# A change to a kernel

A Trainium2 kernel in raw Bass. Each change is traced through the code before it is run; then its result is given, and at the end why.

## The inputs

From the reference program:

~~~python
kernel_name = 'mk_xattn_ffn_d4_seqx_r8_81bec6'
~~~

The reference program's inputs, by name, type and shape:

~~~text
x: float32 [32, 128, 128]
ctx_1024: float32 [32, 128, 128]
fside_Bx16_0: float32 [32, 16]
mask_BxS2_if0: int32 [32, 128]
L0_xattn_w_q: float32 [128, 128]
L0_xattn_b_q: float32 [128]
L0_xattn_w_k: float32 [128, 128]
L0_xattn_b_k: float32 [128]
L0_xattn_w_v: float32 [128, 128]
L0_xattn_b_v: float32 [128]
L0_xattn_w_out: float32 [128, 128]
L0_xattn_b_out: float32 [128]
L0_ffn_w_freq_real: float32 [128, 128]
L0_ffn_w_freq_imag: float32 [128, 128]
L0_ffn_bias: float32 [128]
L1_xattn_Wk: float32 [128, 128]
L1_xattn_bk: float32 [128]
L1_xattn_Wv: float32 [128, 128]
L1_xattn_bv: float32 [128]
L1_xattn_Wq: float32 [128, 128]
L1_xattn_bq: float32 [128]
L1_xattn_Woff: float32 [80, 128]
L1_xattn_boff: float32 [80]
L1_xattn_Wo: float32 [128, 128]
L1_xattn_bo: float32 [128]
L1_ffn_gate_w: float32 [8, 128]
L1_ffn_w_up: float32 [8, 384, 128]
L1_ffn_w_down: float32 [8, 128, 192]
L1_ffn_sg_gate: float32 [192, 128]
L1_ffn_sg_up: float32 [192, 128]
L1_ffn_sg_down: float32 [128, 192]
L2_xattn_ln1_w: float32 [128]
L2_xattn_ln1_b: float32 [128]
L2_xattn_ln2_w: float32 [128]
L2_xattn_ln2_b: float32 [128]
L2_xattn_Wq: float32 [128, 1024]
L2_xattn_Wkv: float32 [128, 2048]
L2_xattn_Wout: float32 [1024, 128]
L2_ffn_router_w: float32 [128, 8]
L2_ffn_router_b: float32 [8]
L2_ffn_w1: float32 [8, 128, 1024]
L2_ffn_w2: float32 [8, 512, 128]
L3_xattn_Wq: float32 [128, 128]
L3_xattn_bq: float32 [128]
L3_xattn_Wk: float32 [128, 128]
L3_xattn_bk: float32 [128]
L3_ffn_gate_w: float32 [64, 128]
L3_ffn_gate_bias: float32 [64]
L3_ffn_Wg: float32 [64, 88, 128]
L3_ffn_Wu: float32 [64, 88, 128]
L3_ffn_Wd: float32 [64, 128, 88]
L3_ffn_Sg: float32 [176, 128]
L3_ffn_Su: float32 [176, 128]
L3_ffn_Sd: float32 [128, 176]
~~~

## The kernel

This version passes the check below. Parts that the changes do not touch are left out, as marked.

~~~python
from contextlib import ExitStack
import numpy as np
import concourse.bass as bass
from concourse import mybir
F32 = mybir.dt.float32
BF16 = mybir.dt.bfloat16
I32 = mybir.dt.int32
U16 = mybir.dt.uint16
U32 = mybir.dt.uint32
ALU = mybir.AluOpType
ACT = mybir.ActivationFunctionType
X = mybir.AxisListType.X
ds = bass.ds
P = 128
B = 32
GB = 4
G = B // GB
GT = GB * P
# ... lines 19 to 21 left out
H = 16
# ... lines 23 to 25 left out
    def __init__(self, sem, per, earlier=0):
        self.sem, self.per, self.credit = sem, per, per + 1 + earlier
    def at(self, g, n):
        return g * self.per + (self.credit + n)
# ... lines 30 to 47 left out
def more(g, b):
    return not isinstance(g, int) or g * GB + b < B
# ... lines 50 to 61 left out
    def take(self, n, dt=F32):
        words = n if dt == F32 else (n + 1) // 2
        assert self.used + words <= self.words, (self.used, words, self.words)
        at = self.words - self.used - words if self.from_end else self.used
        v = self.tensor[:, at:at + words]
        self.used += words
        return v if dt == F32 else v.bitcast(dt)
class Core:
    def __init__(self, nc, ctx, dram):
# ... lines 71 to 76 left out
        self.ln_rstd_done = self.counter("ln_rstd_done", 1)
        self.ln_xn_done = self.counter("ln_xn", GB)
        self.ln_turned = self.counter("ln_turned", 2)
        self.ln_copied = self.counter("ln_copied", 2)
# ... lines 81 to 84 left out
    def counter(self, name, per):
        s = Counter(self.sem(name), per)
        self.credits.append(s)
        return s
# ... lines 89 to 100 left out
def layernorm(core, src, start, dst_t, t_scale=None, t_bias=None, taken=False, twice=False, buffers=None):
# ... lines 102 to 163 left out
    def act(a):
        with a.Fori(0, G) as g:
            for half in range(2):
                a.wait_ge(turned.sem, turned.at(g, half + 1))
                out = dst_t[:, ds(g * GT + half * 2 * P, 2 * P)]
# ... lines 169 to 176 left out
def stage_attention0(core, arena, start):
# ... lines 178 to 184 left out
    kT = arena.take(GT)
    qm = [arena.take(GT) for _ in range(GB)]
# ... lines 187 to 191 left out
    nm2 = [arena.take(P, BF16) for _ in range(2)]
    nmT = [arena.take(P, BF16) for _ in range(2)]
    pT = [arena.take(GT) for _ in range(2 * QUADS)]
# ... lines 195 to 238 left out
    def dve(v):
# ... lines 240 to 254 left out
        def split_max(g, b, c):
# ... lines 256 to 258 left out
            parts = nm2[b % 2].rearrange("p (j s h) -> p j s h", s=2, h=H)
            every = n.unsqueeze(1).to_broadcast([P, 4, H])
            c.link(nc.vector.tensor_copy(parts[:, :, 0, :], every))
            nc.vector.tensor_tensor(parts[:, :, 1, :], every, parts[:, :, 0, :], ALU.subtract).then_inc(nms.sem, 1)
# ... lines 263 to 421 left out
def stage_fourier_ffn(core, arena, start):
# ... lines 423 to 428 left out
    xT = arena.take(GT)
# ... lines 430 to 432 left out
    ct = core.counter("f0_ct", 2)
    yd = core.counter("f0_yd", 2)
    xd = core.counter("f0_xd", 2)
    def load(s):
        s.dma_start(w, d["f0_w"]).then_inc(w_in, 16)
    def pool(p):
        fns["pool"](p)
        p.wait_ge(*ln_done)
        with p.Fori(0, G) as g:
            for half in range(2):
                p.wait_ge(yd.sem, yd.at(g, half - 1))
                nc.gpsimd.tensor_copy(xT[:, half * 2 * P:(half + 1) * 2 * P],
                                      xnT[:, ds(g * GT + half * 2 * P, 2 * P)]).then_inc(ct.sem, 1)
    def pe(t):
        fns["pe"](t)
        t.wait_ge(w_in, 16)
        nc.tensor.matmul(bank[4][:, 0:P], wr, cos, start=True, stop=False)
        nc.tensor.matmul(bank[4][:, 0:P], wi, sin, start=False, stop=True)
        nc.tensor.matmul(bank[4][:, P:2 * P], wi, cos, start=True, stop=False)
        nc.tensor.matmul(bank[4][:, P:2 * P], wr, msin, start=False, stop=True).then_inc(pre, 1)
        t.wait_ge(prec, 1)
        nc.tensor.matmul(bank[5][:, 0:P], ab[:, 0:P], cos, start=True, stop=False)
        nc.tensor.matmul(bank[5][:, 0:P], ab[:, P:2 * P], msin, start=False, stop=True).then_inc(pre, 1)
        t.wait_ge(prec, 2)
        with t.Fori(0, G) as g:
            for half in range(2):
                t.wait_ge(ct.sem, ct.at(g, half + 1))
                t.wait_ge(xd.sem, xd.at(g, half - 1))
                for b in range(2):
                    out = bank[2 + half][:, b * P:(b + 1) * P]
                    nc.tensor.matmul(out, xT[:, (half * 2 + b) * P:(half * 2 + b + 1) * P], m, start=True, stop=False)
                    ins = nc.tensor.matmul(out, core.ones_row, core.bias["ffn0"], start=False, stop=True)
                ins.then_inc(yd.sem, 1)
    def act(a):
        fns["act"](a)
        a.wait_ge(pre, 1)
        nc.scalar.activation(ab, bank[4][:, 0:2 * P], ACT.Copy).then_inc(prec, 1)
        a.wait_ge(pre, 2)
        nc.scalar.activation(m, bank[5][:, 0:P], ACT.Copy, scale=1.0 / P).then_inc(prec, 1)
    def dve(v):
        fns["dve"](v)
        with v.Fori(0, G) as g:
            for half in range(2):
                v.wait_ge(yd.sem, yd.at(g, half + 1))
                xs = x[:, ds(g * GT + half * 2 * P, 2 * P)]
                nc.vector.tensor_tensor(xs, xs, bank[2 + half][:, 0:2 * P], ALU.add).then_inc(xd.sem, 1)
                v.wait_ge(xd.sem, xd.at(g, half + 1))
                for b in (2 * half, 2 * half + 1):
                    take_stats(core, g * GB + b)
    return dict(load=load, pool=pool, dve=dve, pe=pe, act=act), [(xd.sem, xd.at(G, 0))]
def run_lagged(step, eng, chain=None, links=0):
    c = lambda g: (Chain(eng, chain, g, links),) if chain else ()
    with eng.Fori(0, G - 2) as g:
        cs = c(g)
        for b in range(2, GB + 2):
            step(g, b, *cs)
        assert not chain or cs[0].n == links + chain.per, (cs[0].n, links, chain.per)
    cs = c(G - 2)
    for b in range(2, 2 * GB + 2):
        step(G - 2, b, *cs)
def stage_attention1(core, arena, start):
    nc, d, bank = core.nc, core.dram, core.bank
    x, xnT, ctxT = core.x, core.xnT, core.ctxT
    NK, DH = 5, P // H
    R = H * NK
    OCTS = R // 8
    NO = GB * OCTS
    MOST = P - 16
    PIECE = H * P
    OWN = 4
    SCALE = 0.5 / DH ** 0.5
    w = arena.take(P + R + 2 * P + P)
    wq, woff, wkv, wo = w[:, 0:P], w[:, P:P + R], w[:, P + R:3 * P + R], w[:, 3 * P + R:4 * P + R]
    vecs = arena.take(2 + R)
    bq, token, ref = vecs[:, 0:1], vecs[:, 1:2], vecs[:, 2:2 + R]
    mask_i = arena.take(B)
    om, ones, slen, rslen = arena.take(B), arena.take(P), arena.take(B), arena.take(B)
    qpT, qn = arena.take(GT), arena.take(GT)
    cT = arena.take(GT)
    t_, n_, m_, ix, i0, dx = (arena.take(GB * R) for _ in range(6))
    w01 = arena.take(GB * R * 2)
# ... lines 514 to 520 stand in the diff
    mxs, sm = arena.take(H), arena.take(H)
    gv = [arena.take(2 * R * DH) for _ in range(2)]
    pv = arena.take(2 * R * DH)
    cxT = arena.take(P)
    places = nc.dram_tensor("a1_places", (GB, R, P), BF16, kind="Internal").ap()
    sampled = [bank[0], bank[1], bank[4], bank[5]]
    q_bank, rows_bank = bank[3], bank[2].bitcast(BF16)
    w_in, set_, pre = core.sem("a1_w_in"), core.sem("a1_set"), core.sem("a1_pre")
    lens = core.sem("a1_lens")
    fns, ln_done = layernorm(core, x, start, dst_t=xnT, taken=True)
    qpj = core.counter("a1_qpj", 1)
    qpc = core.counter("a1_qpc", 1)
    qtn = core.counter("a1_qtn", 2)
    qnc = core.counter("a1_qnc", 2)
    off = core.counter("a1_off", 1)
    offr = core.counter("a1_offr", 1)
    idx = core.counter("a1_idx", 1)
    rtt = core.counter("a1_rtt", GB)
    rtc = core.counter("a1_rtc", GB)
    ct = core.shared_counter("att_ct", GB, G)
    kvp = core.shared_counter("att_pj", GB, G)
# ... lines 542 to 548 stand in the diff
    hot = core.shared_counter("att_ex", GB * OWN, G)
    sq = core.counter("a1_sq", GB * 2 * (NK - OWN))
    hota = core.counter("a1_hota", GB * (NK - OWN))
    gat = core.shared_counter("att_av", NO, G)
    kp = core.shared_counter("att_nat", GB * NK, G)
    gc = core.shared_counter("att_mx", GB * NK, G)
    scd = core.shared_counter("att_nms", GB, G)
    exd = core.shared_counter("att_nmt", GB, G)
    pwd = core.shared_counter("att_qm_p", GB, G)
    awd = core.shared_counter("att_nmc", GB, G)
    vpd = core.shared_counter("att_aon", GB, G)
    cxt = core.shared_counter("att_aoc", GB, G)
    cxc = core.counter("a1_cxc", GB)
    yd = core.shared_counter("att_yd", GB, G)
# ... lines 563 to 569 stand in the diff
        s.dma_start(mask_i.bitcast(I32), d["a1_maskT"]).then_inc(w_in, 16)
    def pool(p):
        for sem, n in start:
            p.wait_ge(sem, n)
        nc.gpsimd.memset(ones, 1.0).then_inc(set_, 1)
        for t in kvs:
            nc.gpsimd.memset(t, 0.0).then_inc(kzero, 1)
        fns["pool"](p)
        def turn_in(g, b):
            p.wait_ge(kvp.sem, kvp.at(g, b - GB + 1))
            at = b % GB * P
            nc.gpsimd.tensor_copy(cT[:, at:at + P], ctxT[:, ds((g * GB + b) * P, P)]).then_inc(ct.sem, 1)
        def split_kv(g, b):
            k4 = parts(b)
            p.wait_ge(kvl.sem, kvl.at(g, 2 * b + 1))
            nc.gpsimd.tensor_tensor(k4[:, 2, 0], kvr, k4[:, 1, 0], ALU.subtract).then_inc(kvl.sem, 1)
        def sample_weights(g, b):
            p.wait_ge(pwd.sem, pwd.at(g, b + 1))
            at = b % GB * 2 * R
            nc.gpsimd.tensor_tensor(aw.rearrange("p (k i h) -> p k i h", i=2, h=H),
                                    w01[:, at:at + 2 * R].rearrange("p (k i h) -> p k i h", i=2, h=H),
                                    pw.rearrange("p (k h) -> p k h", h=H).unsqueeze(2).to_broadcast([P, NK, 2, H]),
                                    ALU.mult).then_inc(awd.sem, 1)
        def weigh_values(g, b):
            p.wait_ge(awd.sem, awd.at(g, b + 1))
            p.wait_ge(gc.sem, gc.at(g, (b + 1) * NK))
            p.wait_ge(cxt.sem, cxt.at(g, b))
            nc.gpsimd.tensor_tensor(pv.rearrange("p (r e) -> p r e", e=DH),
# ... lines 598 to 622 stand in the diff
            s.wait_ge(stored.sem, stored.at(g, 16 * (b + 1)))
            for k in range(NK):
                s.wait_ge(gat.sem, gat.at(g, (b - 2) * OCTS + 2 * (k + 1)))
                s.dma_start(hots[b % 2][:, k * PIECE:(k + 1) * PIECE],
# ... lines 627 to 638 stand in the diff
        for n in range(2, B):
            step(n // GB, n % GB)
    def pe(t):
        fns["pe"](t)
        t.wait_ge(w_in, 48)
        t.wait_ge(set_, 1)
        t.wait_ge(pre, 1)
        nc.tensor.matmul(bank[7][:, 0:B], ones, om, start=True, stop=True).then_inc(lens, 1)
        t.wait_ge(lens, 2)
        t.wait_ge(*ln_done)
        def project_q(g, b):
            t.wait_ge(qnc.sem, qnc.at(g, (b - 2) // 2 + 1))
            nc.tensor.matmul(q_bank, wq, xnT[:, ds((g * GB + b) * P, GT)], start=True, stop=True).then_inc(qpj.sem, 1)
        def offsets(g, b):
            t.wait_ge(qpc.sem, qpc.at(g, b // GB + 1))
            for i in range(GB):
                out = q_bank[:, i * R:(i + 1) * R]
                nc.tensor.matmul(out, qpT[:, i * P:(i + 1) * P], woff, start=True, stop=False)
                ins = nc.tensor.matmul(out, core.ones_row, core.bias["a1_off"], start=False, stop=True)
            ins.then_inc(off.sem, 1)
        def turn_q(g, b):
            t.wait_ge(qpc.sem, qpc.at(g, b // GB + 1))
            t.wait_ge(offr.sem, offr.at(g, b // GB + 1))
            for i in (b % GB, b % GB + 1):
                ins = nc.tensor.transpose(q_bank[:, i * P:(i + 1) * P], qpT[:, i * P:(i + 1) * P], core.ident)
            ins.then_inc(qtn.sem, 1)
        def project_kv(g, b):
            t.wait_ge(ct.sem, ct.at(g, b + 1))
            t.wait_ge(kvd.sem, kvd.at(g, b))
            out, at = bank[6][:, 0:2 * P], b % GB * P
            nc.tensor.matmul(out, cT[:, at:at + P], wkv, start=True, stop=False)
            nc.tensor.matmul(out, core.ones_row, core.bias["a1_kv"], start=False, stop=True).then_inc(kvp.sem, 1)
        def turn_rows(g, b):
            t.wait_ge(idx.sem, idx.at(g, b // GB + 1))
            t.wait_ge(rtc.sem, rtc.at(g, b))
            nc.tensor.transpose(rows_bank[0:R, b % 2 * P:(b % 2 + 1) * P], rows[:, b % GB * R:(b % GB + 1) * R],
                                core.ident_b).then_inc(rtt.sem, 1)
        def sample(g, n):
# ... lines 677 to 683 stand in the diff
                if k < OWN:
# ... lines 685 to 691 stand in the diff
                for s in range(3):
                    ins = nc.tensor.matmul(sampled[c % 4][:, h * 4 * DH:(h + 1) * 4 * DH],
                                           hots[b % 2][:, at:at + P],
                                           k5[:, s, :, :, h * DH:(h + 1) * DH], start=s == 0, stop=s == 2)
            ins.then_inc(gat.sem, 1)
        def sum_ctx(g, b):
            t.wait_ge(vpd.sem, vpd.at(g, b + 1))
            t.wait_ge(cxc.sem, cxc.at(g, b))
            t.wait_ge(xd.sem, xd.at(g, b))
            for r in range(2 * NK):
                ins = nc.tensor.matmul(bank[7][:, 0:P], pv[:, r * P:(r + 1) * P], core.ident,
                                       start=r == 0, stop=r == 2 * NK - 1)
            ins.then_inc(cxt.sem, 1)
        def project_out(g, b):
            t.wait_ge(cxc.sem, cxc.at(g, b + 1))
            nc.tensor.matmul(bank[7][:, P:2 * P], cxT, wo, start=True, stop=False)
            nc.tensor.matmul(bank[7][:, P:2 * P], core.ones_row, core.bias["a1_out"], start=False, stop=True) \
                .then_inc(yd.sem, 1)
        def step(g, b):
            if not more(g, b):
                sum_ctx(g, b - 2)
                project_out(g, b - 2)
# ... lines 714 to 721 stand in the diff
                    project_out(g, b - 2)
                if m == 4 and b % 2 == 0 and more(g, b + 2):
                    turn_q(g, b + 2)
                if m == 5 and more(g, b + 2):
                    turn_rows(g, b + 2)
                if m == 6 and b % GB == 0 and more(g, b + 4):
                    project_q(g, b + 4)
                if m == 8 and b % GB == 0 and more(g, b + 4):
                    offsets(g, b + 4)
# ... lines 731 to 736 stand in the diff
        step(0, 0)
        step(0, 1)
        run_lagged(step, t)
# ... lines 740 to 746 stand in the diff
        def copy_qn(g, b):
            a.wait_ge(qtn.sem, qtn.at(g, b // 2 + 1))
            a.wait_ge(kp.sem, kp.at(g, (b - 2) * NK))
            at = slice(b % GB * P, (b % GB + 2) * P)
            nc.scalar.activation(qn[:, at], q_bank[:, at], ACT.Copy).then_inc(qnc.sem, 1)
        def copy_rows(g, b):
            a.wait_ge(rtt.sem, rtt.at(g, b + 1))
            a.wait_ge(stored.sem, stored.at(g, 16 * (b - 1)))
            nc.scalar.activation(rT[b % 2][0:R], rows_bank[0:R, b % 2 * P:(b % 2 + 1) * P], ACT.Copy) \
# ... lines 756 to 762 stand in the diff
            nc.scalar.activation(parts(b)[:, 1, 0], kvr, ACT.Copy).then_inc(kvl.sem, 1)
        def halves(b, k, half):
            at = k * PIECE + half * (PIECE // 2)
            return hots[b % 2][:, at:at + PIECE // 2]
        def squares(g, b, k, half):
            if half == 0:
                a.wait_ge(landed[b % 2][k].sem, landed[b % 2][k].at(g, 16 * (b // 2 + 1)))
            nc.scalar.activation(halves(b, k, half), halves(b, k, half), ACT.Square, bias=token, scale=-1.0) \
                .then_inc(sq.sem, 1)
        def hits(g, b, k, half):
            a.wait_ge(sq.sem, sq.at(g, 2 * (b * (NK - OWN) + k - OWN) + half + 1))
            ins = nc.scalar.activation(halves(b, k, half), halves(b, k, half), ACT.Relu, bias=ones[:, 0:1], scale=-1.0)
            if half == 1:
                ins.then_inc(hota.sem, 1)
        def copy_values(g, b, k):
            c = b * NK + k
            a.wait_ge(kp.sem, kp.at(g, c + 1))
            a.wait_ge(vpd.sem, vpd.at(g, b - 1))
            nc.scalar.activation(gv[b % 2][:, k * 2 * P:(k + 1) * 2 * P].rearrange("p (i h e) -> p i h e", i=2, h=H),
                                 sampled[c % 4].rearrange("p (h i v e) -> p i h v e", h=H, i=2, v=2)[:, :, :, 1, :],
                                 ACT.Copy).then_inc(gc.sem, 1)
        def exps(g, b):
            a.wait_ge(scd.sem, scd.at(g, b + 1))
            nc.scalar.activation(ee, sc, ACT.Exp, scale=SCALE).then_inc(exd.sem, 1)
        def copy_ctx(g, b):
            a.wait_ge(cxt.sem, cxt.at(g, b + 1))
            a.wait_ge(yd.sem, yd.at(g, b))
            nc.scalar.activation(cxT, bank[7][:, 0:P], ACT.Copy).then_inc(cxc.sem, 1)
        def step(g, b):
            if b and more(g, b - 1):
                copy_values(g, b - 1, NK - 1)
            if b >= 2:
                copy_ctx(g, b - 2)
            if b and more(g, b - 1):
# ... lines 797 to 810 stand in the diff
            if more(g, b + 2):
                copy_rows(g, b + 2)
            copy_values(g, b, 2)
            if more(g, b + 1):
                hits(g, b + 1, NK - 1, 0)
            if b % GB == 0 and more(g, b + 4):
                copy_q(g, b + 4)
            copy_values(g, b, 3)
            if more(g, b + 1):
                hits(g, b + 1, NK - 1, 1)
        a.wait_ge(set_, 1)
# ... lines 822 to 827 stand in the diff
        for half in range(2):
            squares(0, 0, NK - 1, half)
        for half in range(2):
            hits(0, 0, NK - 1, half)
        step(0, 0)
        step(0, 1)
        run_lagged(step, a)
    def dve(v):
        fns["dve"](v)
        v.wait_ge(w_in, 48)
        v.wait_ge(set_, 1)
        nc.vector.tensor_scalar(om, mask_i.bitcast(I32), -1.0, 1.0, ALU.mult, ALU.add).then_inc(pre, 1)
        v.wait_ge(lens, 1)
        nc.vector.tensor_scalar(slen, bank[7][:, 0:B], -1.0, None, ALU.add).then_inc(lens, 1)
        v.wait_ge(lens, 2)
        nc.vector.reciprocal(rslen, slen).then_inc(lens, 1)
        v.wait_ge(lens, 3)
        v3 = lambda a: a.rearrange("p (b r) -> p b r", b=GB)
        w4 = w01.rearrange("p (b i h) -> p b i h", i=2, h=H)
        by_head = lambda a: a.rearrange("p (b h) -> p b h", h=H)
        def spread(row, g, b):
            return row[:, ds(g * GB + b, GB)].unsqueeze(2).to_broadcast([P, GB, R])
        def wrap_turns(g, b, c):
            v.wait_ge(off.sem, off.at(g, b // GB + 1))
            nc.vector.tensor_tensor(v3(t_), v3(q_bank[:, 0:GB * R]),
                                    ref.unsqueeze(1).to_broadcast([P, GB, R]), ALU.add).then_inc(offr.sem, 1)
            v.wait_ge(offr.sem, offr.at(g, b // GB + 1))
            c.link(nc.vector.tensor_tensor(t_, t_, token.to_broadcast([P, GB * R]), ALU.add))
            c.link(nc.vector.tensor_tensor(v3(n_), v3(t_), spread(rslen, g, b), ALU.mult))
            c.link(nc.vector.tensor_scalar(n_, n_, -0.5, MAGIC, ALU.add, ALU.add))
        def wrap_rest(g, b, c):
            sl = spread(slen, g, b)
            c.link(nc.vector.scalar_tensor_tensor(v3(n_), v3(n_), MAGIC, sl, ALU.subtract, ALU.mult))
            c.link(nc.vector.tensor_tensor(t_, t_, n_, ALU.subtract))
            c.link(nc.vector.scalar_tensor_tensor(v3(m_), v3(t_), 0.0, sl, ALU.is_lt, ALU.mult))
            c.link(nc.vector.tensor_tensor(t_, t_, m_, ALU.add))
        def wrap_last(g, b, c):
            sl = spread(slen, g, b)
            c.link(nc.vector.tensor_tensor(v3(m_), v3(t_), sl, ALU.is_ge))
            c.link(nc.vector.tensor_tensor(v3(m_), v3(m_), sl, ALU.mult))
            c.link(nc.vector.tensor_tensor(t_, t_, m_, ALU.subtract))
        def cells(g, b, c):
            c.link(nc.vector.tensor_scalar(ix, t_, P / (P - 1.0), -0.5, ALU.mult, ALU.add))
            c.link(nc.vector.tensor_scalar(i0, ix, -0.5, MAGIC, ALU.add, ALU.add))
            c.link(nc.vector.tensor_scalar(i0, i0, MAGIC, None, ALU.subtract))
            c.link(nc.vector.tensor_tensor(dx, ix, i0, ALU.subtract))
        def place_rows(g, b):
            v.wait_ge(rtt.sem, rtt.at(g, b))
            nc.vector.tensor_scalar(rows, i0, 0.0, None, ALU.max).then_inc(idx.sem, 1)
        def cell_weights(g, b, c):
            v.wait_ge(awd.sem, awd.at(g, b))
            nc.vector.scalar_tensor_tensor(w4[:, :, 1], by_head(i0), 0.0, by_head(dx), ALU.is_ge, ALU.mult)
            c.link(nc.vector.tensor_scalar(t_, dx, -2.0, 1.0, ALU.mult, ALU.add))
            c.link(nc.vector.scalar_tensor_tensor(n_, i0, 0.0, t_, ALU.is_ge, ALU.mult))
            c.link(nc.vector.tensor_tensor(w4[:, :, 0], by_head(n_), by_head(dx), ALU.add))
        def rest_part(g, b):
            v.wait_ge(kvh.sem, kvh.at(g, b + 1))
            v.wait_ge(kvl.sem, kvl.at(g, 2 * b))
            nc.vector.tensor_tensor(kvr, bank[6][:, 0:2 * P], parts(b)[:, 0, 0], ALU.subtract).then_inc(kvd.sem, 1)
        def onehot(g, b, k):
            v.wait_ge(landed[b % 2][k].sem, landed[b % 2][k].at(g, 16 * (b // 2 + 1)))
            piece = hots[b % 2][:, k * PIECE:(k + 1) * PIECE]
            nc.vector.tensor_scalar(piece, piece, token, None, ALU.is_equal).then_inc(hot.sem, 1)
        def key_products(g, b, k):
            c = b * NK + k
            v.wait_ge(gat.sem, gat.at(g, b * OCTS + 2 * (k + 1)))
            if k == 0:
                v.wait_ge(qnc.sem, qnc.at(g, b // 2 + 1))
            g4 = sampled[c % 4].rearrange("p (h i v e) -> p i h v e", h=H, i=2, v=2)[:, :, :, 0, :]
            q4 = qn[:, b % GB * P:(b % GB + 1) * P].rearrange("p (h e) -> p h e", h=H)
            nc.vector.tensor_tensor(prod[:, k * 2 * P:(k + 1) * 2 * P].rearrange("p (i h e) -> p i h e", i=2, h=H), g4,
                                    q4.unsqueeze(1).to_broadcast([P, 2, H, DH]), ALU.mult).then_inc(kp.sem, 1)
        def scores(g, b, ch):
            at = b % GB * 2 * R
            v.wait_ge(kp.sem, kp.at(g, (b + 1) * NK))
            ch.link(nc.vector.tensor_reduce(s2, prod.rearrange("p (r e) -> p r e", e=DH), X, ALU.add))
            ch.link(nc.vector.tensor_tensor(s2, s2, w01[:, at:at + 2 * R], ALU.mult))
            s4 = s2.rearrange("p (k i h) -> p k i h", i=2, h=H)
            s3 = by_head(sc)
            ch.link(nc.vector.tensor_tensor(s3, s4[:, :, 0], s4[:, :, 1], ALU.add))
            ch.link(nc.vector.tensor_reduce(mxs, sc.rearrange("p (k h) -> p h k", h=H), X, ALU.max))
            nc.vector.tensor_tensor(s3, s3, mxs.unsqueeze(1).to_broadcast([P, NK, H]), ALU.subtract) \
                .then_inc(scd.sem, 1)
        def weights(g, b, ch):
            v.wait_ge(exd.sem, exd.at(g, b + 1))
            ch.link(nc.vector.tensor_reduce(sm, ee.rearrange("p (k h) -> p h k", h=H), X, ALU.add))
            ch.link(nc.vector.reciprocal(sm, sm))
            v.wait_ge(awd.sem, awd.at(g, b))
            nc.vector.scalar_tensor_tensor(by_head(pw), by_head(ee), 0.5, sm.unsqueeze(1).to_broadcast([P, NK, H]),
                                           ALU.mult, ALU.mult).then_inc(pwd.sem, 1)
        def update(g, b):
            v.wait_ge(yd.sem, yd.at(g, b + 1))
            xs = x[:, ds((g * GB + b) * P, P)]
            nc.vector.tensor_tensor(xs, xs, bank[7][:, P:2 * P], ALU.add).then_inc(xd.sem, 1)
        def step(g, b, c):
            if b and more(g, b - 1):
                key_products(g, b - 1, NK - 1)
                scores(g, b - 1, c)
            if not more(g, b):
                if more(g, b - 1):
                    weights(g, b - 1, c)
# ... lines 929 to 936 stand in the diff
            if b % GB == 2 and more(g, b + 2):
                place_rows(g, b + 2)
            if b >= 2:
                update(g, b - 2)
            for k in range(1, NK):
                if k < NK - 1:
                    key_products(g, b, k)
                if k < OWN and more(g, b + 1):
                    onehot(g, b + 1, k)
                if k == 1 and b % GB == 1 and more(g, b + 3):
                    wrap_rest(g, b + 3, c)
                if k == 2 and b % GB == 1 and more(g, b + 3):
                    wrap_last(g, b + 3, c)
                if k == 3 and b % GB == 1 and more(g, b + 3):
                    cells(g, b + 3, c)
            if b % GB == 0:
                cell_weights(g, b, c)
            if b % GB == 0 and more(g, b + 4):
                wrap_turns(g, b + 4, c)
# ... lines 956 to 961 stand in the diff
        place_rows(0, 0)
        for k in range(OWN):
            onehot(0, 0, k)
        step(0, 0, c)
        step(0, 1, c)
        run_lagged(step, v, chain, c.n)
    return dict(load=load, sp=sp, pool=pool, dve=dve, pe=pe, act=act), [(xd.sem, xd.at(G, 0))]
def stage_attention2(core, arena, start):
    nc, d, bank = core.nc, core.dram, core.bank
    x, xnT = core.x, core.xnT
    DH = 64
    TILES = H * DH // P
    SCALE = DH ** -0.5
    w = arena.take(4 * TILES * P)
    wq, wk, wv, wo = (w[:, i * TILES * P:(i + 1) * TILES * P] for i in range(4))
    lnp = arena.take(4)
    shift = arena.take(B * TILES)
    nat_buf, gain, cnT = arena.take(B * P), arena.take(B * TILES), arena.take(B * P)
    qT = arena.take(TILES * GT)
    kT = arena.take(TILES * GT)
    cT = arena.take(GT)
    v_rows = arena.take(GB * H * DH)
    nm, total, share = (arena.take(2 * H) for _ in range(3))
    probs = [arena.take(H * P) for _ in range(2)]
    pT = [[arena.take(GT) for _ in range(2)] for _ in range(2)]
    aoT = arena.take(H * DH)
    nat_bank, turned_bank, proj_bank = (bank[0], bank[6]), (bank[2], bank[3]), (bank[1], bank[5])
    Q0, K0, Q1, K1 = range(4)
    def columns(t, b):
        return slice(t * GT + b % GB * P, t * GT + (b % GB + 1) * P)
    def heads(b, half, part):
        at = b % 2 * H + half * 8 + part * 4
        return slice(at, at + 4)
    def probs_of(b, half, part):
        at = (half * 2 + part) * GT
        return probs[b % 2][:, at:at + GT]
    w_in, ctx_in, gain_set = (core.sem(f"a2_{n}") for n in ("w_in", "ctx_in", "gain_set"))
    ln_x, x_done = layernorm(core, x, start, dst_t=xnT, t_scale=lnp[:, 2:3], t_bias=lnp[:, 3:4], taken=True, twice=True)
    ln_ctx, ctx_done = layernorm(core, nat_buf, [(ctx_in, 16), (w_in, 48)] + start, dst_t=cnT,
                                 t_scale=lnp[:, 0:1], t_bias=lnp[:, 1:2],
                                 buffers=(qT[:, 0:6 * B], qT[:, 6 * B:10 * B], qT[:, 10 * B:11 * B]))
    pj = core.shared_counter("att_pj", 4 * GB, G)
    vp = core.shared_counter("att_proj", 2 * GB, G)
    qd = core.shared_counter("att_qd", 2 * GB, G)
    kc = core.shared_counter("att_kvc", 2 * GB, G)
    vc = core.shared_counter("att_qkv", 2 * GB, G)
    ct = core.shared_counter("att_ct", GB, G)
    nat = core.shared_counter("att_nat", 2 * GB, G)
    mx = core.shared_counter("att_mx", 2 * GB, G)
    ex = core.shared_counter("att_ex", 2 * GB, G)
    inv = core.shared_counter("att_nms", 2 * GB, G)
    norm = core.shared_counter("att_nmt", 2 * GB, G)
    tp = core.shared_counter("att_st", 4 * GB, G)
    pc = core.shared_counter("att_nmc", 4 * GB, G)
    av = core.shared_counter("att_av", 2 * GB, G)
    aon = core.shared_counter("att_aon", 2 * GB, G)
    yd = core.shared_counter("att_yd", GB, G)
    xd = core.shared_counter("att_xd", GB, G)
    def load(s):
        s.dma_start(w, d["a2_w"]).then_inc(w_in, 16)
        s.dma_start(lnp, d["a2_ln"]).then_inc(w_in, 16)
        s.dma_start(shift, d["a2_shift"]).then_inc(w_in, 16)
        s.dma_start(nat_buf, d["ctx"]).then_inc(ctx_in, 16)
    def pool(p):
        for f in (ln_x, ln_ctx):
            f["pool"](p)
        p.wait_ge(*ctx_done)
        def turn_in(g, b):
            p.wait_ge(vp.sem, vp.at(g, 2 * (b - GB + 1)))
            nc.gpsimd.tensor_copy(cT[:, b % GB * P:(b % GB + 1) * P], cnT[:, ds((g * GB + b) * P, P)]).then_inc(ct.sem, 1)
        def normalise(g, b, half):
            p.wait_ge(inv.sem, inv.at(g, 2 * b + half + 1))
            rows3 = probs[b % 2][:, half * 2 * GT:(half + 1) * 2 * GT].rearrange("p (h k) -> p h k", k=P)
            at = b % 2 * H + half * 8
            nc.gpsimd.tensor_tensor(rows3, rows3, share[:, at:at + 8].unsqueeze(2).to_broadcast([P, 8, P]),
                                    ALU.mult).then_inc(norm.sem, 1)
        def step(g, b):
            normalise(g, b, 1)
            if more(g, b + 2):
                turn_in(g, b + 2)
            if more(g, b + 1):
                normalise(g, b + 1, 0)
        turn_in(0, 0)
        turn_in(0, 1)
# ... lines 1046 to 1048 left out
    def dve(v):
# ... lines 1050 to 1059 left out
        def scale_q(g, b, half):
            v.wait_ge(pj.sem, pj.at(g, 4 * b + (Q1 if half else Q0) + 1))
            for i in range(4):
                t = half * 4 + i
                col = (g * GB + b) * TILES + t
                at = t * GT + b % GB * P
# ... lines 1066 to 1113 left out
    def pe(t):
# ... lines 1115 to 1152 left out
        def project_v(g, b, half, queries):
# ... lines 1154 to 1158 left out
            nc.tensor.matmul(proj_bank[half], cT[:, b % GB * P:(b % GB + 1) * P], wv[:, half * GT:(half + 1) * GT],
# ... lines 1160 to 1208 left out
    def act(a):
# ... lines 1210 to 1216 left out
        def copy_v(g, b, half):
            a.wait_ge(vp.sem, vp.at(g, 2 * b + half + 1))
            at = b % GB * H * DH + half * GT
            nc.scalar.activation(v_rows[:, at:at + GT], proj_bank[half], ACT.Copy).then_inc(vc.sem, 1)
# ... lines 1221 to 1231 left out
        def copy_out(g, b, half):
            a.wait_ge(av.sem, av.at(g, 2 * b + half + 1))
            a.wait_ge(yd.sem, yd.at(g, b))
            nc.scalar.activation(aoT[:, half * GT:(half + 1) * GT], bank[4], ACT.Copy).then_inc(aon.sem, 1)
# ... lines 1236 to 1262 left out
def attention3(core, arena, start):
# ... lines 1264 to 1268 left out
    qT, kT, pT = arena.take(GT), arena.take(GT), arena.take(GT)
# ... lines 1270 to 1290 left out
        for sem, n in start:
# ... lines 1292 to 1300 left out
    def pe_scores(t, g):
        t.wait_ge(pc.sem, pc.at(g, 0))
        nc.tensor.matmul(bank[0], w[:, 0:P], xnT[:, ds(g * GT, GT)], start=True, stop=True).then_inc(pj.sem, 1)
        nc.tensor.matmul(bank[1], w[:, P:2 * P], ctxT[:, ds(g * GT, GT)], start=True, stop=True) \
# ... lines 1305 to 1339 left out
    def act_values(a, g):
        a.wait_ge(nmt.sem, nmt.at(g, 1))
        nc.scalar.activation(nmT, bank[3].bitcast(BF16)[:, 0:GT], ACT.Copy).then_inc(nmc.sem, 1)
# ... lines 1343 to 1369 left out
class Router:
    def __init__(self, core, arena, tag, experts, links, steps, group):
        self.group = group
        self.core, self.e, self.steps = core, experts, steps
# ... lines 1374 to 1382 left out
        self.asked = core.counter(f"{tag}_asked", steps)
        self.answered = core.counter(f"{tag}_answered", steps)
        self.chain = core.counter(f"{tag}_chain", links)
# ... lines 1386 to 1505 left out
def stage_experts(tag, make_router, experts, top_k, shared, width, rows, quads, router_bias=None, before=None, group=GB):
# ... lines 1507 to 1521 left out
    def stage(core, arena, start):
# ... lines 1523 to 1541 left out
        scratch = arena.take(n_bufs * GT)
        bufs = [scratch[:, i * GT:(i + 1) * GT] for i in range(n_bufs)]
# ... lines 1544 to 1549 left out
        index = [arena.take(KH).bitcast(U32) for _ in range(2)]
        total, n_tiles, ends, starts, rest = (arena.take(experts) for _ in range(5))
# ... lines 1552 to 1556 left out
        y_index = [arena.take(4).bitcast(U32) for _ in range(quads)]
        y_weight = [arena.take(4) for _ in range(quads)]
# ... lines 1559 to 1614 left out
        slots = [xnT[:, i * GT:(i + 1) * GT] for i in range(8)]
# ... lines 1616 to 1728 left out
        def pe(t):
# ... lines 1730 to 1732 left out
            def shared_part(g, u):
                for k in range(2):
# ... lines 1735 to 1737 left out
                    nc.tensor.matmul(bank[u % 2 * 2 + k][0:rows, :], up[:, col:col + rows],
                                     xnT[:, ds(g * GT, GT)], start=True, stop=True).then_inc(ud.sem, 1)
# ... lines 1740 to 1868 left out
        def act(a):
# ... lines 1870 to 1917 left out
            def silu(g, u):
                a.wait_ge(gu.sem, gu.at(g, u + 1))
                a.wait_ge(hn.sem, hn.at(g, u - 1))
                gate, _, out = unit_views(u, sgs[u % 2])
# ... lines 1922 to 1953 left out
        def dve(v):
# ... lines 1955 to 1993 left out
            def add_shared(g, e):
                v.wait_ge(yd.sem, yd.at(g, e + 1))
                v.wait_ge(xd.sem, xd.at(g, e))
                xs_ = x[:, ds(g * GT, GT)]
# ... lines 1998 to 2099 left out
            def hidden(g, u):
# ... lines 2101 to 2103 left out
                _, upper, sg_ = unit_views(u, sgs[u % 2])
                _, _, out = unit_views(u, hs[u % 2])
# ... lines 2106 to 2118 left out
            with v.Fori(0, G // 2) as g:
                c = Chain(v, mixing, g)
                for i in range(4):
                    v.wait_ge(ga[i].sem, ga[i].at(g, 16))
                    xs_ = x[:, ds((4 * g + i) * (2 * P), 2 * P)].rearrange("p (s d) -> p s d", s=2)
                    parts = gathered[i].rearrange("p (s w) -> p s w", s=2)
# ... lines 2125 to 2127 left out
                    while width_ > P:
                        width_ //= 2
                        c.link(nc.vector.tensor_tensor(parts[:, :, 0:width_], parts[:, :, 0:width_],
                                                       parts[:, :, width_:2 * width_], ALU.add))
                    nc.vector.tensor_tensor(xs_, xs_, parts[:, :, 0:P], ALU.add).then_inc(mixed.sem, 1)
# ... lines 2133 to 2142 left out
def build(nc, d, out, last_stage):
    with ExitStack() as ctx:
        core = Core(nc, ctx, d)
        core.x = core.sb("x", B * P)
        core.ctxT = core.sb("ctxT", B * P)
        core.xnT = core.sb("xnT", B * P)
        core.ln_stat, core.ln_moments = core.sb("ln_stat", 6 * B)[:, :], core.sb("ln_moments", 4 * B)[:, :]
        core.ln_rstd, core.ln_xn = core.sb("ln_rstd", B)[:, :], core.sb("ln_xn", GT)
        consts = core.sb("consts", sum(CONSTS.values()))
        at = 0
# ... lines 2153 to 2155 left out
        core.held = core.sem("held")
        core.ident, core.ones_row = core.const["ident"], core.const["ones_row"]
        core.head_mask, core.neg_half = core.const["head_mask"], core.const["neg_half"]
        bias = core.sb("bias_rows", sum(BIAS_ROWS.values()))
        core.bias, at = {}, 0
# ... lines 2161 to 2164 left out
        core.bias_all, core.bf16_all = bias[:, :], cb[:, :]
        core.ident_b, core.sel_head = cb[:, 0:P], cb[:, P:P + H * P]
        core.earlier_b, core.ones_b = cb[:, P + H * P:2 * P + H * P], cb[:, 2 * P + H * P:3 * P + H * P]
# ... lines 2168 to 2178 left out
        def _(s):
# ... lines 2180 to 2196 left out
        def _(t):
# ... lines 2198 to 2200 left out
        def _(a):
# ... lines 2202 to 2204 left out
        def _(v):
# ... lines 2206 to 2208 left out
        def _(p):
# ... lines 2210 to 2233 left out
def lay_out(a):
    rows = np.zeros((P, sum(BIAS_ROWS.values())), np.float32)
    parts = {"a0_v": [a["L0_xattn_b_v"]], "a0_out": [a["L0_xattn_b_out"]], "ffn0": [a["L0_ffn_bias"]],
             "a1_kv": [a["L1_xattn_bk"], a["L1_xattn_bv"]], "a1_off": [a["L1_xattn_boff"].reshape(H, 5).T.reshape(-1)],
             "a1_out": [a["L1_xattn_bo"]], "router2": [a["L2_ffn_router_b"]]}
    rows[0] = np.concatenate([v for n in BIAS_ROWS for v in parts[n]])
# ... lines 2240 to 2307 left out
~~~

## The check

Each version is built for the chip and then run in the instruction-level simulator with its race detector on. The run must end, and the outputs must be finite and agree with the reference within bounds. A version can fail by a data race, a semaphore race, a deadlock, NaN or inf, wrong values, a read of memory that it has not written, or a refusal by the build. The simulator fills memory that was never written with NaN and refuses most reads of bytes that still belong to an earlier tile.

## Change 1, to the kernel above

~~~diff
--- before.py
+++ after.py
@@ -514,7 +514,7 @@
     rows = arena.take(GB * R, BF16)
     rT = [arena.take(P, BF16) for _ in range(2)]
     hots = [arena.take(R * P, BF16) for _ in range(2)]
-    kvs = [arena.take(3 * GT, BF16) for _ in range(2)]
+    kvs = [arena.take(3 * GT, BF16) for _ in range(GB)]
     kvr = arena.take(2 * P)
     prod = arena.take(2 * R * DH)
     s2, sc, ee, pw, aw = (arena.take(n) for n in (2 * R, R, R, R, 2 * R))
@@ -542,7 +542,7 @@
     kvh = core.shared_counter("att_qd", GB, G)
     kvd = core.shared_counter("att_kvc", GB, G)
     kvl = core.counter("a1_kvl", 2 * GB)
-    kvx = core.counter("a1_kvx", 32 * GB)
+    kvx = [core.counter(f"a1_kvx{i}", 16 * GB) for i in range(2)]
     kzero = core.sem("a1_kzero")
     stored = core.counter("a1_stored", 16 * GB)
     landed = [[core.counter(f"a1_landed{i}{k}", 16 * GB // 2) for k in range(NK)] for i in range(2)]
@@ -563,7 +563,7 @@
     xd = core.shared_counter("att_xd", GB, G)
     chain = core.shared_counter("att_chain", 17 + GB * (4 + 2), G)
     def parts(b):
-        return kvs[b % 2].rearrange("p (s i n) -> p s i n", s=3, i=2)
+        return kvs[b % GB].rearrange("p (s i n) -> p s i n", s=3, i=2)
     def load(s):
         s.dma_start(w, d["a1_w"]).then_inc(w_in, 16)
         s.dma_start(vecs, d["a1_vecs"]).then_inc(w_in, 16)
@@ -598,25 +598,27 @@
                                     gv[b % 2].rearrange("p (r e) -> p r e", e=DH),
                                     aw.unsqueeze(2).to_broadcast([P, 2 * R, DH]), ALU.mult).then_inc(vpd.sem, 1)
         def step(g, b):
+            if more(g, b + 3):
+                turn_in(g, b + 3)
             if more(g, b + 2):
-                turn_in(g, b + 2)
-            if more(g, b + 1):
-                split_kv(g, b + 1)
+                split_kv(g, b + 2)
             if b and more(g, b - 1):
                 sample_weights(g, b - 1)
                 weigh_values(g, b - 1)
         turn_in(0, 0)
         turn_in(0, 1)
+        turn_in(0, 2)
         split_kv(0, 0)
+        split_kv(0, 1)
         step(0, 0)
         step(0, 1)
         run_lagged(step, p)
     def sp(s):
-        s.wait_ge(kzero, 2)
+        s.wait_ge(kzero, GB)
         def shift_kv(g, b):
             s.wait_ge(kvl.sem, kvl.at(g, 2 * (b + 1)))
-            s.dma_start(parts(b)[0:MOST, :, 1], parts(b)[1:MOST + 1, :, 0]).then_inc(kvx.sem, 16)
-            s.dma_start(parts(b)[MOST:P - 1, :, 1], parts(b)[MOST + 1:P, :, 0]).then_inc(kvx.sem, 16)
+            s.dma_start(parts(b)[0:MOST, :, 1], parts(b)[1:MOST + 1, :, 0]).then_inc(kvx[b % 2].sem, 16)
+            s.dma_start(parts(b)[MOST:P - 1, :, 1], parts(b)[MOST + 1:P, :, 0]).then_inc(kvx[b % 2].sem, 16)
         def spread_places(g, b):
             s.wait_ge(rtc.sem, rtc.at(g, b + 1))
             s.dma_start(places[b % GB], rT[b % 2][0:R]).then_inc(stored.sem, 16)
@@ -627,12 +629,12 @@
                             places[b % GB, k * H:(k + 1) * H, :].rearrange("r q -> (r q)").unsqueeze(0)
                             .to_broadcast([P, PIECE])).then_inc(landed[b % 2][k].sem, 16)
         def step(g, b):
-            if more(g, b + 1):
-                shift_kv(g, b + 1)
             if more(g, b + 2):
+                shift_kv(g, b + 2)
                 spread_places(g, b + 2)
         shift_kv(0, 0)
         spread_places(0, 0)
+        shift_kv(0, 1)
         spread_places(0, 1)
         step(0, 0)
         step(0, 1)
@@ -677,7 +679,7 @@
             b, m = divmod(n, OCTS)
             c = b * NK + m // 2
             if m == 0:
-                t.wait_ge(kvx.sem, kvx.at(g, 32 * (b + 1)))
+                t.wait_ge(kvx[b % 2].sem, kvx[b % 2].at(g, 32 * (b // 2 + 1)))
             if m % 2 == 0:
                 t.wait_ge(gc.sem, gc.at(g, c - 3))
                 k = m // 2
@@ -685,7 +687,7 @@
                     t.wait_ge(hot.sem, hot.at(g, b * OWN + k + 1))
                 else:
                     t.wait_ge(hota.sem, hota.at(g, b * (NK - OWN) + k - OWN + 1))
-            k5 = kvs[b % 2].rearrange("p (s i k e) -> p s i k e", s=3, i=2, k=2)
+            k5 = kvs[b % GB].rearrange("p (s i k e) -> p s i k e", s=3, i=2, k=2)
             for j in range(8):
                 h = m % 2 * 8 + j
                 at = (m * 8 + j) * P
@@ -714,8 +716,8 @@
                 return
             for m in range(OCTS):
                 sample(g, b * OCTS + m)
-                if m == 1 and more(g, b + 1):
-                    project_kv(g, b + 1)
+                if m == 1 and more(g, b + 2):
+                    project_kv(g, b + 2)
                 if m == 1 and b >= 2:
                     sum_ctx(g, b - 2)
                 if m == 3 and b >= 2:
@@ -731,6 +733,7 @@
         project_q(0, 0)
         offsets(0, 0)
         project_kv(0, 0)
+        project_kv(0, 1)
         turn_q(0, 0)
         turn_rows(0, 0)
         turn_rows(0, 1)
@@ -740,7 +743,7 @@
     def act(a):
         fns["act"](a)
         a.wait_ge(w_in, 48)
-        a.wait_ge(kzero, 2)
+        a.wait_ge(kzero, GB)
         def copy_q(g, b):
             a.wait_ge(qpj.sem, qpj.at(g, b // GB + 1))
             nc.scalar.activation(qpT, q_bank, ACT.Identity, bias=bq).then_inc(qpc.sem, 1)
@@ -756,7 +759,7 @@
                 .then_inc(rtc.sem, 1)
         def high_part(g, b):
             a.wait_ge(kvp.sem, kvp.at(g, b + 1))
-            a.wait_ge(gat.sem, gat.at(g, (b - 1) * OCTS))
+            a.wait_ge(gat.sem, gat.at(g, (b - 3) * OCTS))
             nc.scalar.activation(parts(b)[:, 0, 0], bank[6][:, 0:2 * P], ACT.Copy).then_inc(kvh.sem, 1)
         def middle_part(g, b):
             a.wait_ge(kvd.sem, kvd.at(g, b + 1))
@@ -797,14 +800,15 @@
                 exps(g, b - 1)
             if not more(g, b):
                 return
-            if more(g, b + 1):
-                high_part(g, b + 1)
+            if more(g, b + 2):
+                high_part(g, b + 2)
             copy_values(g, b, 0)
             if more(g, b + 1):
                 squares(g, b + 1, NK - 1, 0)
             copy_values(g, b, 1)
+            if more(g, b + 2):
+                middle_part(g, b + 2)
             if more(g, b + 1):
-                middle_part(g, b + 1)
                 squares(g, b + 1, NK - 1, 1)
             if b % 2 == 0 and more(g, b + 2):
                 copy_qn(g, b + 2)
@@ -822,6 +826,8 @@
         copy_q(0, 0)
         high_part(0, 0)
         middle_part(0, 0)
+        high_part(0, 1)
+        middle_part(0, 1)
         copy_qn(0, 0)
         copy_rows(0, 0)
         copy_rows(0, 1)
@@ -929,8 +935,9 @@
                 update(g, b - 2)
                 return
             key_products(g, b, 0)
+            if more(g, b + 2):
+                rest_part(g, b + 2)
             if more(g, b + 1):
-                rest_part(g, b + 1)
                 onehot(g, b + 1, 0)
             if b:
                 weights(g, b - 1, c)
@@ -956,6 +963,7 @@
         c = Chain(v, chain, 0)
         wrap_turns(0, 0, c)
         rest_part(0, 0)
+        rest_part(0, 1)
         wrap_rest(0, 0, c)
         wrap_last(0, 0, c)
         cells(0, 0, c)
~~~

### Trace

**Step 1. The hunks, in order.**
- `kvs`: 2 buffers become GB = 4, each `3 * GT` BF16 (768 words, 3072 bytes per partition).
- `kvx`: one counter of per 128 becomes two of per `16 * GB` = 64, `a1_kvx0` and `a1_kvx1`.
- `parts(b)` indexes `b % GB`.
- Pool: `turn_in` runs 3 ahead and `split_kv` 2 ahead; the prologue gains `turn_in(0, 2)` and `split_kv(0, 1)`.
- SP: `kzero` wait becomes 4; `shift_kv` runs 2 ahead, signals `kvx[b % 2]`, and `shift_kv(0, 1)` joins the prologue.
- PE: `sample` waits on `kvx[b % 2]` at `32 * (b // 2 + 1)`; `k5` uses `b % GB`; `project_kv` (bank 6) runs 2 ahead.
- ACT: `kzero` 4; `high_part` waits `gat` at `(b - 3) * OCTS`; high and middle parts run 2 ahead.
- DVE: `rest_part` (bank 6, `kvr`) runs 2 ahead, with `rest_part(0, 1)` in the prologue.

**Step 2. Space.** Growth is 1536 words, 6144 bytes. The stage's takes sum to: 592 + 82 + 256 + 1024 + 512 + 1920 + 640 + 160 + 128 + 10240 + 3072 + 256 + 1280 + 560 + 32 + 2560 + 1280 + 128 = 24722 words. `stage_attention2` takes 32868 words, so the `take` assertion has room. The arena size and the rule for laying neighbouring stages out are left out. If attention2's preloaded tensors (`w`, `lnp`, `shift`, `nat_buf`, 8452 words) sit at the other end, both need 33174 words. That is 306 more than attention2 alone. The total cannot be formed; a residual risk stays. One more semaphore is used, and the total count is not printed either.

**Step 3. Are all four buffers initialised?** Pool runs `for t in kvs: memset(t, 0.0).then_inc(kzero, 1)`, so `kzero` reaches 4. ACT and SP both wait for `GB` = 4. Partition P-1 of the `i = 1` half is written by no DMA (the second covers `MOST:P - 1`) and keeps its zero in each buffer. Every user is behind ACT or SP.

**Step 4. Does `high_part` overwrite a buffer still in use?** Block n reuses block n-4. Samples of blocks 0..n-4 number (n-3)*10, exactly `gat.at(g, (b - 3) * OCTS)`. For n = 4 that is 10, all of block 0. For n = 31 it is blocks 0..27. For n = 0 it is -30 against a credit of 129 plus earlier counts, so it passes. PE's matmuls complete in program order, as the Trainium skill states in "TensorE: Matmul & The Clock Gate", so the tenth increment covers the block. The shift DMAs of n-4 are also done: `sample` m = 0 waited for them before its matmuls. SP's writes to the `i = 1` half wait for `kvl` 2(n+1), which includes `middle_part(n)`, behind that same `gat` wait.

**Step 5. Can `kvx` be met by another block's increments?** Each block adds 32, and each parity has two blocks per group, hence 64 = per. Block 0 waits 32, block 2 waits 64, block 4 waits 96, block 1 waits 32 on its own semaphore. Partial increments of b and b+2 would be dangerous if both were in flight: only the full count means all data landed ("DMA: Bandwidth & Descriptors"). `shift_kv(b+2)` needs `kvl` 2(b+3), hence `middle_part(b+2)`, hence `kvd` b+3, hence `rest_part(b+2)`, hence `kvh` b+3, hence `high_part(b+2)`, hence `kvp` b+3 from `project_kv(b+2)`. PE issues that at m = 1 of step b, after the m = 0 wait for block b. So b+2 cannot start before b's count was seen. Blocks b and b+1 may overlap, but use different semaphores.

**Step 6. `kvr` and `kvl`, now filled earlier but still single.** `rest_part(n)` waits `kvl.at(g, 2 * b)`: middle and split of n-1 both done. `middle_part(n)` waits `kvd` n+1, and `split_kv(n)` waits `kvl` 2n+1. Could `middle_part(n+1)` supply an increment meant for `split_kv(n)`? It needs `rest_part(n+1)`, which needs 2(n+1), including `split_kv(n)`. The order of increments is unique.

**Step 7. Bank 6 and `cT`.** `project_kv(n)` waits `kvd.at(g, b)`: DVE's read of n-1 is complete, and ACT's read preceded that through `kvh`. ACT and DVE never read bank 6 together, since `rest_part` waits for `kvh`. For `cT`, `turn_in(n)` waits `kvp` at n-3, that is `project_kv(n-4)`, the previous user of slot n % 4. Block 3 waits count 0; block 4 waits 1.

**Step 8. Prologue deadlock?** PE does `project_kv(0, 0)`, then `project_kv(0, 1)` waits `ct` 2 and `kvd` 1. DVE passes `wrap_turns` (PE issued `offsets` earlier), and `rest_part(0, 0)` gives `kvd` 1 after ACT's `high_part(0, 0)`. ACT then does `middle_part(0, 0)`, Pool `split_kv(0, 0)`, so `kvl` = 2. ACT's `high_part(0, 1)` gets `kvp` 2, `rest_part(0, 1)` gets `kvh` 2 and `kvl` 2, then middle and split of block 1 follow. SP stands at `spread_places(0, 0)` until `copy_rows(0, 0)`, which follows `middle_part(0, 1)` on ACT and needs nothing of `shift_kv(0, 1)`. No circle.

**Step 9. Middle step b.** PE's samples 0 and 1 need `kvx` of b, from step b-2, and `gc` 5b-3, from ACT's step b-1. `project_kv(b+2)` needs `turn_in(b+2)` and `rest_part(b+1)`, both of step b-1. ACT reaches `high_part(b+2)` after `copy_ctx(b-2)`, whose `sum_ctx` follows `project_kv(b+2)` at m = 1 and needs `weigh_values(b-2)`, Pool step b-1. DVE does `key_products(b, 0)`, then `rest_part(b+2)`, which waits `kvh` b+3. ACT's `high_part(b+2)` stands before `copy_values(b, 0)`, so DVE is released before ACT needs `kp` 5b+1 or 5b+2.

`middle_part(b+2)` follows `copy_values(b, 1)`. That needs DVE's `key_products(b, 1)`, behind `update(b-2)`, which needs `project_out(b-2)` at PE m = 3. PE's m = 2 needs only `gc` 5b-2. Pool then passes `split_kv(b+2)` and delivers `awd` b, which DVE needs only in `cell_weights`. SP's `shift_kv(b+2)` ahead of `spread_places(b+2)` delays work needed by `onehot(b+1+1, 0)` in step b+1. ACT's middle part does not depend on it. No cycle appears.

**Step 10. Loop ends.** In the loop g reaches 5 and b reaches 5, so `turn_in` reaches block 20+8 = 28; the tail starts at 24+5 = 29. `split_kv`, `project_kv` and the others reach 27, then 28 through 31, stopped by `more(g, b + 2)`. Totals: `ct`, `kvp`, `kvh`, `kvd` 32 each, `kvl` 64, each `kvx` 512 = 8 * 64. Shared counters leave this stage at the same values. The DVE chain count is untouched, since `rest_part` adds no link.

**Step 11. Forecast.** No fault was found. The riskiest new access is `high_part(b)` rewriting the buffer of block b-4, closed by `a.wait_ge(gat.sem, gat.at(g, (b - 3) * OCTS))`. Next is the shared `kvx` parity, closed by the chain of step 5. What remains open is unseen space and semaphore totals. The version is expected to pass.

Verdict before the run: it passes the check (chance of passing: 90 in 100).

### Result

The version passed the check.

## Why change 1 passed

A near version failed with a semaphore race:

~~~text
SemaphoreRace: SP (I-196) increments semaphore 152:a1_kvx from 161 to 177 and is not ordered after PE (I-3836)'s wait for it >= 161, which can be met by SP (I-181) (incremented it to 161) and also by this update: on hardware the wait may pass after either.
~~~

From that version to this one:

~~~diff
--- before.py
+++ after.py
@@ -543,5 +543,5 @@
     kvd = core.shared_counter("att_kvc", GB, G)
     kvl = core.counter("a1_kvl", 2 * GB)
-    kvx = core.counter("a1_kvx", 32 * GB)
+    kvx = [core.counter(f"a1_kvx{i}", 16 * GB) for i in range(2)]
     kzero = core.sem("a1_kzero")
     stored = core.counter("a1_stored", 16 * GB)
@@ -618,6 +618,6 @@
         def shift_kv(g, b):
             s.wait_ge(kvl.sem, kvl.at(g, 2 * (b + 1)))
-            s.dma_start(parts(b)[0:MOST, :, 1], parts(b)[1:MOST + 1, :, 0]).then_inc(kvx.sem, 16)
-            s.dma_start(parts(b)[MOST:P - 1, :, 1], parts(b)[MOST + 1:P, :, 0]).then_inc(kvx.sem, 16)
+            s.dma_start(parts(b)[0:MOST, :, 1], parts(b)[1:MOST + 1, :, 0]).then_inc(kvx[b % 2].sem, 16)
+            s.dma_start(parts(b)[MOST:P - 1, :, 1], parts(b)[MOST + 1:P, :, 0]).then_inc(kvx[b % 2].sem, 16)
         def spread_places(g, b):
             s.wait_ge(rtc.sem, rtc.at(g, b + 1))
@@ -680,5 +680,5 @@
             c = b * NK + m // 2
             if m == 0:
-                t.wait_ge(kvx.sem, kvx.at(g, 32 * (b + 1)))
+                t.wait_ge(kvx[b % 2].sem, kvx[b % 2].at(g, 32 * (b // 2 + 1)))
             if m % 2 == 0:
                 t.wait_ge(gc.sem, gc.at(g, c - 3))
~~~

The easiest place to break is the completion count of the shift DMAs, because they now run two blocks ahead. `shift_kv(0, 1)` can be issued before PE has met its wait for block 0.

In the near version both blocks raised the single `kvx`, with per 128 and credit 129. PE's block 0 wait was for 129 + 32 = 161. The message names exactly this: I-181 brings `a1_kvx` to 161, and I-196 raises it to 177 with nothing ordering it after PE's wait. I-196 is block 1's first DMA: 177 is 129 plus three increments of 16, and SP issues two DMAs per block. "DMA: Bandwidth & Descriptors" states the matching rule: with two DMAs in flight on one semaphore, the later one's engine completions can fill the earlier one's count.

`.then_inc(kvx[b % 2].sem, 16)` sends neighbouring blocks to different semaphores. Blocks b and b+2 still share one. `shift_kv(b + 2)` waits for `kvl`, which needs `middle_part`, `rest_part`, `high_part` and finally `project_kv(g, b + 2)`. PE issues that at `m == 1`, after the `m == 0` wait for block b.

In the original kernel one semaphore sufficed: shifts ran one ahead, and `project_kv(g, b + 1)` at `m == 1` put the next shift behind the current wait.

On a chip. No chip run of this version is shown, and a pass in the simulator leaves that open.

The trace in hindsight. The forecast was right. Step 5 decided it: blocks b and b+1 use different semaphores, and b+2 cannot start until PE has passed its wait for b.

Step 9 is false in one remark: "`awd` b, which DVE needs only in `cell_weights`". `weights(g, b, ch)`, called for that block in step b+1, also has `v.wait_ge(awd.sem, awd.at(g, b))`. The conclusion stands, since that wait comes in step b+1 and Pool delivers `awd` b in step b. "PE's m = 2 needs only `gc` 5b-2" is false too: with `k` = 1 below `OWN`, `sample` also has `t.wait_ge(hot.sem, hot.at(g, b * OWN + k + 1))`. That count comes from `onehot(b, 1)`, which DVE issues in step b-1, so it closes no cycle.

The sums 24722, 32868 and 33174 and the total 512 recount correctly. Step 2 left space and the semaphore total open because those lines are left out; the check found no fault in either.

To carry over. When a change issues DMAs further ahead, check for each completion wait whether the next DMA on the same semaphore is ordered after that wait or after the increments that the wait counts. If it is ordered after neither, order it or separate the semaphores, and prove that the blocks still sharing one are ordered.
